# A change to a kernel

A Trainium2 kernel in raw Bass. Each change is traced through the code before it is run; then its result is given, and at the end why.

## The inputs

From the reference program:

~~~python
kernel_name = 'mk_cond_resid_d4_seqx_r8_14c954'
~~~

The reference program's inputs, by name, type and shape:

~~~text
x: float32 [32, 32, 512]
itok_Bx16_0_63: int32 [32, 16]
itok_B_207_1644: int32 [32]
itok_B_2_6: int32 [32]
itok_B_0_23: int32 [32]
itok_B_0_7: int32 [32]
L0_cond_Wq: float32 [4096, 512]
L0_cond_Wk: float32 [1024, 512]
L0_cond_Wv: float32 [1024, 512]
L0_cond_Wo: float32 [512, 4096]
L0_cond_q_norm_w: float32 [128]
L0_cond_k_norm_w: float32 [128]
L0_cond_k_cache: float32 [64, 32, 8, 128]
L0_cond_v_cache: float32 [64, 32, 8, 128]
L1_cond_W_gate: float32 [1376, 512]
L1_cond_W_up: float32 [1376, 512]
L1_cond_W_down: float32 [512, 1376]
L1_cond_A_gate: float32 [1, 16, 16, 512]
L1_cond_B_gate: float32 [1, 16, 1376, 16]
L1_cond_A_up: float32 [1, 16, 16, 512]
L1_cond_B_up: float32 [1, 16, 1376, 16]
L1_cond_A_down: float32 [1, 16, 16, 1376]
L1_cond_B_down: float32 [1, 16, 512, 16]
L2_cond_W: float32 [512, 512]
L2_cond_b: float32 [512]
L2_cond_lora_As: float32 [32, 512, 16]
L2_cond_lora_Bs: float32 [32, 16, 512]
L3_cond_W: float32 [512, 512]
L3_cond_Wr: float32 [8, 512]
L3_cond_A: float32 [8, 16, 512]
L3_cond_B: float32 [8, 512, 16]
~~~

## The kernel

This version passes the check below. Parts that the changes do not touch are left out, as marked.

~~~python
from contextlib import ExitStack
import numpy as np
import concourse.bass as bass
from concourse import mybir
from concourse.alu_op_type import AluOpType as ALU
ACT = mybir.ActivationFunctionType
AX = mybir.AxisListType
F32 = mybir.dt.float32
I32 = mybir.dt.int32
P = 128
B, S, HID = 32, 32, 512
TOK = B * S
TILES = TOK // P
SEQ_PER_TILE = P // S
KT = HID // P
D = 128
HQ, HK = 32, 8
REP = HQ // HK
HALVES = 2
HKH = HK // HALVES
HQH = HQ // HALVES
PAGES, PSIZE, NPP = 64, 32, 16
L = PSIZE * NPP
CHUNKS = L // P
KEYS = L + P
STEPS = HALVES * TILES
PAIRS = SEQ_PER_TILE * HKH
BLOCKS = REP * HKH // 4 + 2
# ... lines 29 to 32 left out
F = 1376
FT = -(-F // P)
FLAST = F - (FT - 1) * P
RANK = 16
SEQ_PER_GROUP = P // RANK
GROUPS = B // SEQ_PER_GROUP
GTOK = TOK // GROUPS
E3 = 8
AR = E3 * RANK + E3
NTOK = 512
# ... lines 43 to 65 left out
        np.arange(0, D, 2, dtype=np.float32) / np.float32(D))).astype(np.float32)
# ... lines 67 to 90 left out
def build(nc, t):
    with ExitStack() as whole:
        def sem(name):
            return whole.enter_context(nc.semaphore(name))
        def sb(scope, name, shape, dt=F32):
            return scope.enter_context(nc.sbuf_tensor(name, shape, dt))
        def ps(scope, name, shape, dt=F32):
            return scope.enter_context(nc.psum_tensor(name, shape, dt))
# ... lines 99 to 104 stand in the diff
        wo = sb(att, "wo", [P, HQH, HID])
        xt = sb(att, "xt", [P, KT, P])
        qT = sb(att, "qT", [P, 2, HKH, SEQ_PER_TILE, P])
        kTn = sb(att, "kTn", [P, 2, HKH, P])
        vN = sb(att, "vN", [P, 2, HKH, D])
        kc = sb(att, "kc", [P, 2, NPP, HKH * PSIZE])
        vc = sb(att, "vc", [P, 2, CHUNKS, HKH * D])
        probs = sb(att, "probs", [P, 2, KEYS])
        pT = sb(att, "pT", [P, 2, KEYS])
        oT = sb(att, "oT", [P, HQH, P])
# ... lines 115 to 120 stand in the diff
        sink = sb(att, "sink", [P, TILES, D])
        sq = sb(att, "sq", [P, 512])
        tq = sb(att, "tq", [P, 512])
# ... lines 124 to 137 stand in the diff
        mm = ps(att, "mm", [P, MM_BANKS, 512])
        seqtok_i = sq[:, 0:TILES].bitcast(I32)
        pos = sq[:, TILES:2 * TILES]
# ... lines 141 to 172 stand in the diff
            return pool_[:, a:a + n]
        w2 = carve(KT * HID).rearrange("p (k h) -> p k h", k=KT)
        a2 = carve(B * KT * RANK).rearrange("p (g k c) -> p g k c", g=GROUPS, k=KT)
        b2 = carve(GROUPS * HID).rearrange("p (g h) -> p g h", g=GROUPS)
        bias2 = carve(KT)
        w3 = carve(KT * HID).rearrange("p (k h) -> p k h", k=KT)
        ar3 = carve(KT * AR).rearrange("p (k c) -> p k c", k=KT)
        b3 = carve(HID)
        lang_i = carve(TILES).bitcast(I32)
        assert off[0] <= 2 * GROUPS * F
        off[0] = 0
        pool_ = act_t[:].rearrange("p f t -> p (f t)")
        lang = carve(TILES)
        route = [carve(TILES * E3).rearrange("p (t e) -> p t e", t=TILES) for _ in range(8)]
        route1 = [carve(TILES) for _ in range(8)]
        hg = carve(TILES * P).rearrange("p (t c) -> p t c", t=TILES)
        hgT = carve(TILES * P).rearrange("p (t c) -> p t c", t=TILES)
        xnat = carve(TILES * HID).rearrange("p (t h) -> p t h", t=TILES)
        res = carve(TILES * HID).rearrange("p (t h) -> p t h", t=TILES)
        const_in = sem("const_in")
        setup_in = sem("setup_in")
        table_in = sem("table_in")
        xt_in = sem("xt_in")
# ... lines 196 to 202 stand in the diff
        block_done = sem("block_done")
        squared = sem("squared")
        summed = sem("summed")
        var_made = sem("var_made")
# ... lines 207 to 210 left out
        roped = sem("roped")
        turned = sem("turned")
# ... lines 213 to 215 left out
        scored = sem("scored")
# ... lines 217 to 224 left out
        pool_went_on = sem("pool_went_on")
        pt_read = sem("pt_read")
        pv_done = sem("pv_done")
# ... lines 228 to 231 left out
        ad_in = sem("ad_in")
        bd_in = sem("bd_in")
        a2_in = sem("a2_in")
        agu_spread = sem("agu_spread")
        ad_spread = sem("ad_spread")
        a2_spread = sem("a2_spread")
        bgu_in = sem("bgu_in")
        agu_in = sem("agu_in")
        wd_in = sem("wd_in")
        wf_in = [sem(f"wf_in{j}") for j in range(2)]
        bf_in = [sem(f"bf_in{j}") for j in range(2)]
        l23_in = sem("l23_in")
        ids_in = sem("ids_in")
        y_turned = sem("y_turned")
        xa_made = sem("xa_made")
        low_done = sem("low_done")
        low_made = sem("low_made")
        gu_done = sem("gu_done")
# ... lines 250 to 268 left out
        def spread_group(raw, group, g, n):
            return (group.rearrange("p k (b r) -> p k b r", b=SEQ_PER_GROUP),
                    raw[:, SEQ_PER_GROUP * g:SEQ_PER_GROUP * (g + 1)].rearrange("p b (k r) -> p k b r", k=n))
        block = whole.enter_context(nc.Block())
        @block.sync
        def _(sp):
            def load_w(n, half):
                sp.dma_start(wqkv[:, n], t["wqkv"][half, n]).then_inc(w_in[n], 16)
            def load_wo(half):
                sp.dma_start(wo[:], t["wo"][half]).then_inc(wo_in, 16)
# ... lines 279 to 295 stand in the diff
            sp.dma_start(ident[:], t["const"][:, C_IDENT:C_IDENT + P]).then_inc(const_in, 16)
            sp.dma_start(keyno[:], t["const"][:, C_KEY:C_KEY + L]).then_inc(const_in, 16)
            sp.dma_start(other[:].rearrange("p a b -> p (a b)"),
                         t["const"][:, C_OTHER:C_OTHER + SEQ_PER_TILE * P]).then_inc(const_in, 16)
            for n in range(1, BLOCKS):
                load_w(n, 0)
# ... lines 302 to 307 stand in the diff
            gather(1, 0, 1)
            with sp.Fori(1, 14) as pair:
                for j in range(2):
                    gather_when_free(2 * pair + j, 0, j)
            for n in range(BLOCKS):
                if n == 4:
                    gather_when_free(28, 0, 0)
                sp.wait_ge(block_done, BLOCKS * (TILES - 1) + n + 1)
                load_w(n, 1)
            for b in range(29, B):
                gather_when_free(b, 0, b % 2)
            for b in range(2):
# ... lines 320 to 401 stand in the diff
            sp.wait_ge(out_sent, 16 * TILES)
        L23_ALL = 16 * (6 + B)
        @block.tensor
        def _(pe):
            def project(n, part, tile, half1):
                b, before = bank_use("block", n, tile=tile)
# ... lines 408 to 415 left out
                if part == 1:
                    last.then_inc(block_done, 1)
            def turn(m, tile):
                b, before = bank_use("turn", m, tile=tile)
                pe.wait_ge(roped, 5 * tile + m + 1)
# ... lines 421 to 423 left out
                last.then_inc(turned, 1)
            def scores(s, k, par):
                b, g = k // HKH, k % HKH
                pe.wait_ge(masked, PAIRS * s + k)
# ... lines 428 to 434 stand in the diff
            def turn_probs(s, k):
                pe.wait_ge(normed, PAIRS * s + k + 1)
                pe.wait_ge(pt_read, PAIRS * s + k)
                for c in range(KEYS // P):
                    last = nc.tensor.transpose(pt_ps[:, c * P:(c + 1) * P], probs[:, k % 2, c * P:(c + 1) * P], ident[:])
                last.then_inc(probs_turned, 1)
            def values(s, k, par):
# ... lines 442 to 447 stand in the diff
                if k == 0:
                    pe.wait_ge(v_read, s + 1)
                nc.tensor.matmul(o_ps[:, 0:P], vN[:, par, g, :], pT[:, k % 2, L:KEYS],
                                 start=False, stop=True).then_inc(pv_done, 1)
# ... lines 452 to 479 left out
            pe.sem_inc(probs_turned, 2)
# ... lines 481 to 495 left out
            pe.wait_ge(y_added, STEPS)
            for tile in range(TILES):
                for k in range(KT):
                    last = nc.tensor.transpose(bank[:, tile, k * P:(k + 1) * P], y[:, tile, k * P:(k + 1) * P], ident[:])
                last.then_inc(y_turned, 1)
            pe.wait_ge(agu_spread, 2 * GROUPS)
            pe.wait_ge(xa_made, TILES)
            for w in range(2):
                for g in range(GROUPS):
                    o = bank[:, 2 * w + g // 2, GTOK * (g % 2):GTOK * (g % 2) + GTOK]
                    for k in range(KT):
                        last = nc.tensor.matmul(o, a_gu[:, w, g, k, :],
# ... lines 508 to 535 stand in the diff
                for f in range(FT):
                    m = P if f < FT - 1 else FLAST
                    last = nc.tensor.matmul(bank[:, g // 2, GTOK * (g % 2):GTOK * (g % 2) + GTOK],
                                            a_d[0:m, g, f, :],
                                            act_t[0:m, f, GTOK * g:GTOK * (g + 1)], start=(f == 0), stop=(f == FT - 1))
                if g % 2 == 1:
                    last.then_inc(low_done, 1)
            pe.wait_ge(wd_in, 16)
            pe.wait_ge(bd_in, 16 * B)
# ... lines 545 to 559 left out
            pe.wait_ge(l23_in, L23_ALL)
            pe.wait_ge(a2_spread, GROUPS)
# ... lines 562 to 612 left out
        def _(act):
            def square(n, tile):
                b, _ = bank_use("block", n, tile=tile)
                act.wait_ge(block_done, BLOCKS * tile + n + 1)
# ... lines 617 to 619 left out
            def read_v(tile, par):
                b, _ = bank_use("block", 5, tile=tile)
                act.wait_ge(block_done, BLOCKS * tile + 6)
# ... lines 623 to 625 left out
                act.sem_inc(bank_free[b], 1)
            def read_turned(m, tile, par):
                b, _ = bank_use("turn", m, tile=tile)
                act.wait_ge(turned, 5 * tile + m + 1)
# ... lines 630 to 633 left out
                else:
                    nc.scalar.copy(kTn[:, par].rearrange("p h t -> p (h t)"), mm[:, b]).then_inc(turn_read, 1)
                act.wait_ge(turn_read, 5 * tile + m + 1)
                act.sem_inc(bank_free[b], 1)
            def exps(s, k):
                act.wait_ge(masked, PAIRS * s + k + 1)
                nc.scalar.activation(probs[:, k % 2], probs[:, k % 2], ACT.Exp, bias=minv[:, k % 2:k % 2 + 1],
                                     scale=-1.0, accum_out=psum_[:, k % 2:k % 2 + 1]).then_inc(exped, 1)
            def read_o(s, k):
                b, g = k // HKH, k % HKH
                act.wait_ge(pv_done, PAIRS * s + k + 1)
# ... lines 645 to 648 left out
            def read_pt(s, k):
                act.wait_ge(probs_turned, 2 + PAIRS * s + k + 1)
                nc.scalar.copy(pT[:, k % 2], pt_ps[:, 0:KEYS]).then_inc(pt_read, 1)
            def load_xt(tile):
                act.wait_ge(block_done, BLOCKS * tile)
# ... lines 654 to 676 left out
                    if k == 12 and load:
                        load_xt(s + 2)
            act.sem_inc(o_free, 1)
            act.sem_inc(oT_free, 1)
# ... lines 681 to 686 stand in the diff
            nc.scalar.activation(sin_t, red[:], ACT.Sin).then_inc(setup_a, 1)
            act.wait_ge(setup_v, 18)
            nc.scalar.activation(cos_t, trig[:], ACT.Sin).then_inc(setup_a, 1)
            act.wait_ge(tables_made, 1)
# ... lines 691 to 699 left out
            exps(0, 1)
            read_pt(0, 0)
            with act.Fori(0, STEPS // 2 - 1) as i:
                step(2 * i, 0)
# ... lines 704 to 712 stand in the diff
                               bank[:, tile].rearrange("p (k t) -> p k t", k=KT)).then_inc(xa_made, 1)
            def silu(f, j, m):
                for n in range(2):
                    act.wait_ge(gu_done, 4 * f + 2 * n + 1)
                    i = 2 * f + n
                    if not isinstance(f, int) or i >= 2:
                        act.wait_ge(act_made, i - 1)
                    nc.scalar.activation(gated[0:m, n, :], bank[0:m, 4 * j + n, :], ACT.Silu).then_inc(silu_done, 1)
# ... lines 721 to 726 left out
            for tile in range(TILES):
                act.wait_ge(x_turned, tile + 1)
                nc.scalar.copy(xnat[:, tile, :], bank[:, 3 + tile % 2, :]).then_inc(xnat_made, 1)
            act.wait_ge(rv, 12)
            nc.scalar.activation(route1[3], route1[2], ACT.Exp).then_inc(ratio_done, 1)
            for h in range(2):
                act.wait_ge(hg_turned, h + 1)
                nc.scalar.copy(hgT[:, 4 * h:4 * h + 4, :], bank[:, 3 + h].rearrange("p (t c) -> p t c", t=4)).then_inc(hgt_made, 1)
        @block.vector
        def _(dve):
            def norm_rows(n, tile):
                b, _ = bank_use("block", n, tile=tile)
                i = 5 * tile + n
                dve.wait_ge(squared, i + 1)
                nc.vector.tensor_reduce(ss, sq[:].rearrange("p (h d) -> p h d", h=4), AX.X, ALU.add).then_inc(summed, 1)
                dve.wait_ge(summed, i + 1)
                nc.vector.tensor_scalar(var, ss, 1.0 / D, ATT_EPS, ALU.mult, ALU.add).then_inc(var_made, 1)
            def scale_rows(n, tile):
                b, _ = bank_use("block", n, tile=tile)
# ... lines 746 to 749 left out
                nc.vector.tensor_tensor(tq[:].rearrange("p (h d) -> p h d", h=4),
                                        mm[:, b].rearrange("p (h d) -> p h d", h=4),
                                        rstd.unsqueeze(2).to_broadcast([P, 4, D]), ALU.mult).then_inc(scaled, 1)
                dve.wait_ge(scaled, i + 1)
                dve.sem_inc(bank_free[b], 1)
            def rope_cos(n, tile):
                i = 5 * tile + n
                dve.wait_ge(roped, i)
                tab = (cosq if n < 4 else cosk)[:, bass.ds(tile % TILES, 1), :].to_broadcast([P, 4, D])
                nc.vector.tensor_tensor(rc[:].rearrange("p (h d) -> p h d", h=4),
                                        tq[:].rearrange("p (h d) -> p h d", h=4), tab, ALU.mult).then_inc(cos_done, 1)
            def make_mask(tile, b):
                i = SEQ_PER_TILE * tile + b
                col = seqlen[:, bass.ds((SEQ_PER_TILE * tile + b) % B, 1)]
                nc.vector.tensor_scalar(mask[:, b % 2, 0:L], keyno[:], col, NEG, ALU.is_ge, ALU.mult).then_inc(mask_made, 1)
                nc.vector.tensor_copy(mask[:, b % 2, L:KEYS], other[:, b, :]).then_inc(mask_made, 1)
            def mask_scores(s, k):
                b = k // HKH
                dve.wait_ge(scored, PAIRS * s + k + 1)
                if k % HKH == 0:
                    dve.wait_ge(mask_made, 2 * (SEQ_PER_TILE * s + b + 1))
                dve.wait_ge(probs_turned, PAIRS * s + k + 1)
                dve.sem_inc(vector_went_on, 1)
                nc.vector.tensor_tensor_reduce(out=probs[:, k % 2], in0=sc[:, 0:KEYS], in1=mask[:, b % 2],
                                               scale=-SCALE, scalar=BIG, op0=ALU.add, op1=ALU.min,
                                               accum_out=minv[:, k % 2:k % 2 + 1]).then_inc(masked, 1)
            def norm_probs(s, k):
                dve.wait_ge(exped, PAIRS * s + k + 1)
                nc.vector.reciprocal(rinv[:, k % 2:k % 2 + 1], psum_[:, k % 2:k % 2 + 1]).then_inc(inverted, 1)
                dve.wait_ge(inverted, PAIRS * s + k + 1)
                nc.vector.tensor_scalar(probs[:, k % 2], probs[:, k % 2], rinv[:, k % 2:k % 2 + 1], None,
                                        ALU.mult).then_inc(normed, 1)
            def add_y(s, last):
                b, _ = bank_use("out", 0, step=s, last=last)
                dve.wait_ge(out_done, s + 1)
                dve.sem_inc(oT_free, 1)
                yt = y[:, bass.ds(s % TILES, 1), :].rearrange("p o h -> p (o h)")
                nc.vector.tensor_tensor(yt, mm[:, b], yt, ALU.add).then_inc(y_added, 1)
                dve.wait_ge(y_added, s + 1)
                dve.sem_inc(bank_free[b], 1)
            def step(s, par, last=False, first=False):
                for k in range(PAIRS):
# ... lines 792 to 806 left out
                    if (k + 2) % HKH == 0:
                        b = (k + 2) // HKH + 1
                        if b < SEQ_PER_TILE:
                            dve.wait_ge(masked, PAIRS * s + k + 2)
                            make_mask(s, b)
                        elif not last:
                            dve.wait_ge(masked, PAIRS * s + k + 2)
                            make_mask(s + 1, b - SEQ_PER_TILE)
                add_y(s, last)
            n_setup = [0]
            def chain(ins):
# ... lines 818 to 824 stand in the diff
            halfd = D // 2
            a3, t3 = (x[:].rearrange("p (t f) -> p t f", t=TILES) for x in (ang, turns))
            chain(nc.vector.tensor_tensor(a3, pos.unsqueeze(2).to_broadcast([P, TILES, halfd]),
                                          freq.unsqueeze(1).to_broadcast([P, TILES, halfd]), ALU.mult))
            def reduce_angle(dst, quarter):
                chain(nc.vector.tensor_scalar(turns[:], ang[:], 1.0 / (2.0 * PI), quarter, ALU.mult, ALU.add))
                chain(nc.vector.tensor_scalar(turns[:], turns[:], ROUND, -ROUND, ALU.add, ALU.add))
                src = ang
                for part in (TWO_PI_1, TWO_PI_2, TWO_PI_3):
                    chain(nc.vector.scalar_tensor_tensor(out=dst[:], in0=turns[:], scalar=-part, in1=src[:],
# ... lines 835 to 843 left out
            for ctab, stab, w in ((cosq, sinq, wq_row), (cosk, sink, wk_row)):
                lo = w[:, 0:halfd].unsqueeze(1).to_broadcast([P, TILES, halfd])
                hi = w[:, halfd:D].unsqueeze(1).to_broadcast([P, TILES, halfd])
                chain(nc.vector.tensor_tensor(ctab[:, :, 0:halfd], c3, lo, ALU.mult))
                chain(nc.vector.tensor_tensor(ctab[:, :, halfd:D], c3, hi, ALU.mult))
                chain(nc.vector.scalar_tensor_tensor(out=stab[:, :, 0:halfd], in0=s3, scalar=-1.0, in1=hi,
# ... lines 850 to 855 stand in the diff
            make_mask(0, 0)
            make_mask(0, 1)
            for n in range(5):
                norm_rows(n, 0)
# ... lines 860 to 862 left out
            norm_probs(0, 0)
            mask_scores(0, 1)
            with dve.Fori(0, STEPS // 2 - 1) as i:
                step(2 * i, 0)
# ... lines 867 to 875 stand in the diff
                                      bank[:, tile].rearrange("p (k t) -> p k t", k=KT)).then_inc(xa_made, 1)
            own2 = own[:].unsqueeze(1).to_broadcast([P, 2, GTOK])
            def keep_own(i, src, dst, scale, done, made):
                dve.wait_ge(done, i)
                nc.vector.scalar_tensor_tensor(out=dst.rearrange("p (g t) -> p g t", g=2),
                                               in0=src.rearrange("p (g t) -> p g t", g=2), scalar=scale, in1=own2,
                                               op0=ALU.mult, op1=ALU.mult).then_inc(made, 1)
# ... lines 883 to 886 left out
            def gate_times_up(f, j, m):
                for n in range(2):
                    dve.wait_ge(gu_done, 4 * f + 2 * n + 2)
                    dve.wait_ge(silu_done, 2 * f + n + 1)
                    nc.vector.tensor_tensor(act_t[0:m, bass.ds(f, 1), NTOK * n:NTOK * (n + 1)].rearrange("p o t -> p (o t)"),
                                            gated[0:m, n, :], bank[0:m, 4 * j + 2 + n, :], ALU.mult).then_inc(act_made, 1)
# ... lines 893 to 900 left out
            for c in range(KT):
                for n in range(2):
                    i = 2 * c + n
                    dve.wait_ge(down_done, i + 1)
                    nc.vector.tensor_tensor(xB[:, c, NTOK * n:NTOK * (n + 1)], bank[:, (i + 2) % 8, :],
                                            xA[:, c, NTOK * n:NTOK * (n + 1)], ALU.add).then_inc(xb_made, 1)
            for h in range(2):
                keep_own(h + 1, bank[:, h, :], low[:, 1, NTOK * h:NTOK * (h + 1)], 2.0, low2_done, low2_made)
            dve.wait_ge(l23_in, L23_ALL)
            for c in range(KT):
                for n in range(2):
# ... lines 912 to 915 left out
                    nc.vector.scalar_tensor_tensor(out=xA[:, c, NTOK * n:NTOK * (n + 1)], in0=bank[:, (i + 2) % 8, :],
                                                   scalar=bias2[:, c:c + 1], in1=xB[:, c, NTOK * n:NTOK * (n + 1)],
                                                   op0=ALU.add, op1=ALU.add).then_inc(x2_made, 1)
# ... lines 919 to 928 left out
            m1, m2, diff, ratio, den, w1, w2_, first = route1
# ... lines 930 to 933 left out
            for tile in range(TILES):
                c0 = AR * (tile % 3) + E3 * RANK
                ins = nc.vector.scalar_tensor_tensor(out=logits[:, tile, :], in0=bias[:, tile, :], scalar=5.0,
# ... lines 937 to 949 left out
            dve.sem_inc(rv, 1)
# ... lines 951 to 966 left out
            for tile in range(TILES):
                dve.wait_ge(lin3_done, tile + 1)
                dve.wait_ge(xnat_made, tile + 1)
                nc.vector.tensor_tensor(res[:, tile, :], bank[:, 5 + tile % 3, :], xnat[:, tile, :], ALU.add).then_inc(res_made, 1)
        @block.gpsimd
        def _(pool):
            def root(i):
                pool.wait_ge(var_made, i + 1)
                nc.gpsimd.tensor_tensor(rstd, var, halfs, ALU.pow).then_inc(rstd_made, 1)
            def rope_sin(n, tile):
                i = 5 * tile + n
                half = D // 2
                pool.wait_ge(scaled, i + 1)
                pool.wait_ge(roped, i)
                pool.sem_inc(pool_went_on, 1)
# ... lines 982 to 984 left out
                tab = stab[:, bass.ds(tile % TILES, 1), :]
                nc.gpsimd.tensor_tensor(r3[:, :, 0:half], t3[:, :, half:D],
                                        tab[:, :, 0:half].to_broadcast([P, 4, half]), ALU.mult)
                nc.gpsimd.tensor_tensor(r3[:, :, half:D], t3[:, :, 0:half],
                                        tab[:, :, half:D].to_broadcast([P, 4, half]), ALU.mult).then_inc(sin_done, 1)
                pool.wait_ge(sin_done, i + 1)
# ... lines 991 to 1004 stand in the diff
                    nc.gpsimd.tensor_copy(*spread_group(a_d_raw, a_d[:, h * GROUPS // 2 + g], g, FT)).then_inc(ad_spread, 1)
            pool.wait_ge(a2_in, 16 * B)
            for g in range(GROUPS):
                nc.gpsimd.tensor_copy(*spread_group(a2_raw, a2[:, g], g, KT)).then_inc(a2_spread, 1)
def kernel(**inputs):
    import numpy as _np
    import concourse.bacc as _bacc
    from concourse import mybir as _mybir
    from concourse.bass_utils import run_bass_kernel_spmd as _run
    a = {k: _np.asarray(v) for k, v in inputs.items()}
    x = a["x"].reshape(TOK, HID)
    def by_k(w):
        return w.T.reshape(-1, P, w.shape[0]).transpose(1, 0, 2)
# ... lines 1018 to 1022 left out
    def rows_f(w):
        w = _np.pad(w, ((0, f_pad), (0, 0)))
        return w.reshape(FT, P, KT, P).transpose(0, 3, 2, 1)
    def low_rank(w, n):
        return w.reshape(w.shape[0], RANK, n, P).transpose(0, 3, 2, 1).reshape(w.shape[0], P, n * RANK)
    l1 = {k[len("L1_cond_"):]: v for k, v in a.items() if k.startswith("L1_cond_")}
    seq = a["itok_B_207_1644"]
    arrays = {
        "x": x.reshape(TILES, P, HID).transpose(1, 0, 2),
        "xt": x.reshape(TILES, P, KT, P).transpose(0, 3, 2, 1),
        "wqkv": wqkv,
# ... lines 1034 to 1040 stand in the diff
        "qnorm": _np.broadcast_to(a["L0_cond_q_norm_w"][None, :], (P, D)),
# ... lines 1042 to 1050 stand in the diff
        "w2": by_k(a["L2_cond_W"]),
        "bias2": a["L2_cond_b"].reshape(KT, P).T,
        "a2": a["L2_cond_lora_As"].reshape(B, KT, P, RANK).transpose(0, 2, 1, 3).reshape(B, P, KT * RANK),
        "b2": a["L2_cond_lora_Bs"],
        "w3": by_k(a["L3_cond_W"]),
        "ar3": by_k(_np.concatenate([a["L3_cond_A"].reshape(E3 * RANK, HID), a["L3_cond_Wr"]])),
        "b3": a["L3_cond_B"].transpose(0, 2, 1).reshape(E3 * RANK, HID),
# ... lines 1058 to 1064 stand in the diff
    build(nc, t)
    r = _run(nc, [arrays], core_ids=[0])
    return r.results[0]["out"].transpose(1, 0, 2).reshape(B, S, HID)
~~~

## The check

Each version is built for the chip and then run in the instruction-level simulator with its race detector on. The run must end, and the outputs must be finite and agree with the reference within bounds. A version can fail by a data race, a semaphore race, a deadlock, NaN or inf, wrong values, a read of memory that it has not written, or a refusal by the build. The simulator fills memory that was never written with NaN and refuses most reads of bytes that still belong to an earlier tile.

## Change 1, to the kernel above

~~~diff
--- before.py
+++ after.py
@@ -99,6 +99,7 @@
         ident = sb(whole, "ident", [P, P])
         own = sb(whole, "own", [P, GTOK])
         small = sb(whole, "small", [P, 2 * E3])
+        ids = sb(whole, "ids", [1, 2 * B], I32)
         y = sb(whole, "y", [P, TILES, HID])
         att = ExitStack()
         wqkv = sb(att, "wqkv", [P, BLOCKS, KT, 512])
@@ -115,6 +116,15 @@
         mask = sb(att, "mask", [P, 2, KEYS])
         keyno = sb(att, "keyno", [P, L])
         other = sb(att, "other", [P, SEQ_PER_TILE, P])
+        rows = sb(att, "rows", [P, 80])
+        seqlen_i = rows[:, 0:B].bitcast(I32)
+        seqlen = rows[:, B:2 * B]
+        minv, psum_, rinv = rows[:, 64:66], rows[:, 66:68], rows[:, 68:70]
+        rows2 = sb(att, "rows2", [P, 16])
+        ss, var, rstd, halfs = (rows2[:, 4 * j:4 * j + 4] for j in range(4))
+        table = sb(att, "table", [B, NPP], I32)
+        vrow = sb(att, "vrow", [P, HALVES * B, CHUNKS], I32)
+        vrow_now = sb(att, "vrow_now", [P, 2, CHUNKS], I32)
         cosq = sb(att, "cosq", [P, TILES, D])
         sinq = sb(att, "sinq", [P, TILES, D])
         cosk = sb(att, "cosk", [P, TILES, D])
@@ -124,14 +134,6 @@
         rc = sb(att, "rc", [P, 512])
         rs = sb(att, "rs", [P, 512])
         qn = sb(att, "qn", [P, 512])
-        rows = sb(att, "rows", [P, 80])
-        seqlen_i = rows[:, 0:B].bitcast(I32)
-        seqlen = rows[:, B:2 * B]
-        minv, psum_, rinv = rows[:, 64:66], rows[:, 66:68], rows[:, 68:70]
-        ss, var, rstd, halfs = rows[:, 70:74], None, None, None
-        rows2 = sb(att, "rows2", [P, 12])
-        var, rstd, halfs = rows2[:, 0:4], rows2[:, 4:8], rows2[:, 8:12]
-        table = sb(att, "table", [B, NPP], I32)
         sc = ps(att, "sc", [P, 1024])
         pt_ps = ps(att, "pt_ps", [P, 1024])
         o_ps = ps(att, "o_ps", [P, 512])
@@ -141,32 +143,37 @@
         freq = sq[:, 64:128]
         step_ = sq[:, 128:129]
         wq_row, wk_row = sq[:, 129:129 + D], sq[:, 129 + D:129 + 2 * D]
+        vpage_i = probs[:, 0, 512:KEYS].bitcast(I32)
+        vpage = probs[:, 1, 512:KEYS]
         ang, turns, red, trig = tq, rc, rs, qn
         sin_t, cos_t = probs[:, 0, 0:512], probs[:, 1, 0:512]
         att.close()
         rest = ExitStack()
+        b_gu = sb(rest, "b_gu", [P, GROUPS, 2, F])
+        w_f0 = sb(rest, "w_f0", [P, 2, KT, P])
+        sb(rest, "gap0", [P, 256])
         xA = sb(rest, "xA", [P, KT, TOK])
         act_t = sb(rest, "act_t", [P, FT, TOK])
-        n_a = 2 * B * KT * RANK
-        a_gu_raw = act_t[:].rearrange("p f t -> p (f t)")[:, 0:n_a].rearrange("p (w b c) -> p w b c", w=2, b=B)
-        a_gu = act_t[:].rearrange("p f t -> p (f t)")[:, n_a:2 * n_a].rearrange(
-            "p (w g k c) -> p w g k c", w=2, g=GROUPS, k=KT)
-        b_gu = sb(rest, "b_gu", [P, 2, GROUPS, F])
         a_d = sb(rest, "a_d", [P, GROUPS, FT, SEQ_PER_GROUP * RANK])
-        b_d = sb(rest, "b_d", [P, GROUPS, HID])
         w_d = sb(rest, "w_d", [P, FT, HID])
         low = sb(rest, "low", [P, 2, TOK])
-        w_f = sb(rest, "w_f", [P, 2, 2, KT, P])
-        b_f = sb(rest, "b_f", [P, 2, 2, GROUPS, P])
-        gated = sb(rest, "gated", [P, 2, NTOK])
-        ids = sb(rest, "ids", [1, 2 * B], I32)
+        sb(rest, "gap1", [P, 1664])
+        a_gu = sb(rest, "a_gu", [P, 2, GROUPS, KT, SEQ_PER_GROUP * RANK])
+        a_gu_raw = sb(rest, "a_gu_raw", [P, B, 2, KT * RANK])
+        w_f1 = sb(rest, "w_f1", [P, 2, KT, P])
+        w_f = (w_f0, w_f1)
         bank = ps(rest, "bank", [P, 8, 512])
         rest.close()
         xB = y[:].rearrange("p t h -> p (t h)").rearrange("p (k t) -> p k t", k=KT)
         a_d_raw = y[:].rearrange("p t h -> p (t h)")[:, 0:B // 2 * FT * RANK].rearrange("p (b c) -> p b c", b=B // 2)
-        a2_raw = w_f[:].rearrange("p j w k m -> p (j w k m)").rearrange("p (b c) -> p b c", b=B)
+        flat = a_gu[:].rearrange("p w g k c -> p (w g k c)")
+        b_d = flat[:, 0:GROUPS * HID].rearrange("p (g h) -> p g h", g=GROUPS)
+        a2_raw = flat[:, GROUPS * HID:GROUPS * HID + B * KT * RANK].rearrange("p (b c) -> p b c", b=B)
+        flat = a_gu_raw[:].rearrange("p b w c -> p (b w c)")
+        b_f = flat[:, 0:4 * GROUPS * P].rearrange("p (j g w m) -> p j g w m", j=2, g=GROUPS, w=2)
+        gated = flat[:, 4 * GROUPS * P:4 * GROUPS * P + 2 * NTOK].rearrange("p (n t) -> p n t", n=2)
         off = [0]
-        pool_ = b_gu[:].rearrange("p w g f -> p (w g f)")
+        pool_ = b_gu[:].rearrange("p g w f -> p (g w f)")
         def carve(n):
             a = off[0]
             off[0] += n
@@ -196,7 +203,10 @@
         y_in = sem("y_in")
         w_in = [sem(f"w_in{n}") for n in range(BLOCKS)]
         wo_in = sem("wo_in")
-        kv_in = [sem(f"kv_in{j}") for j in range(2)]
+        k_in = [sem(f"k_in{j}") for j in range(2)]
+        v_in = [sem(f"v_in{j}") for j in range(2)]
+        vrow_made = sem("vrow_made")
+        vrow_ready = sem("vrow_ready")
         setup_v = sem("setup_v")
         setup_a = sem("setup_a")
         tables_made = sem("tables_made")
@@ -279,17 +289,20 @@
             def gather(b, half, parity):
                 _, pages = nc.values_load_multi_w_load_instructions(
                     bass.at_runtime_partition(table[0:1, :], b), engines=(mybir.EngineType.SP,),
-                    min_val=0, max_val=PAGES - 1)
+                    min_val=0, max_val=PAGES - 1,
+                    skip_runtime_bounds_check_because="block tables hold page numbers")
                 for j, page in enumerate(pages):
                     sp.dma_start(kc[:, parity, j, :],
                                  t["kcache"][half, bass.ds(page, 1)].rearrange("o d k -> (o d) k")
-                                 ).then_inc(kv_in[parity], 16)
-                    sp.dma_start(vc[PSIZE * (j % 4):PSIZE * (j % 4) + PSIZE, parity, j // 4, :],
-                                 t["vcache"][half, bass.ds(page, 1)].rearrange("o k d -> (o k) d")
-                                 ).then_inc(kv_in[parity], 16)
+                                 ).then_inc(k_in[parity], 16)
             def gather_when_free(b, half, parity):
-                sp.wait_ge(pv_done, HKH * (B * half + b - 1))
+                sp.wait_ge(scored, HKH * (B * half + b - 1))
                 gather(b, half, parity)
+            def adapters(first, count, most):
+                _, found = nc.values_load_multi_w_load_instructions(
+                    ids[0:1, bass.ds(first, count)], engines=(mybir.EngineType.SP,), min_val=0, max_val=most,
+                    skip_runtime_bounds_check_because="adapter numbers are below the adapters' count")
+                return found
             sp.dma_start(table[:], t["table"]).then_inc(table_in, 16)
             sp.dma_start(xt[:], t["xt"][0]).then_inc(xt_in, 16)
             load_w(0, 0)
@@ -302,6 +315,8 @@
             sp.wait_ge(table_in, 16)
             gather(0, 0, 0)
             load_wo(0)
+            sp.dma_start(ids[:], t["ids"]).then_inc(ids_in, 16)
+            sp.wait_ge(ids_in, 16)
             sp.dma_start(own[:], t["const"][:, C_OWN:C_OWN + GTOK]).then_inc(const_in, 16)
             sp.dma_start(small[:], t["const"][:, C_EXPERT:C_EXPERT + 2 * E3]).then_inc(const_in, 16)
             sp.dma_start(y[:], t["x"]).then_inc(y_in, 16)
@@ -320,82 +335,78 @@
                 gather_when_free(b, 1, b)
             sp.wait_ge(out_done, TILES)
             load_wo(1)
-            with sp.Fori(1, B // 2) as pair:
+            with sp.Fori(1, B // 2 - 1) as pair:
                 for j in range(2):
                     gather_when_free(2 * pair + j, 1, j)
+            sp.wait_ge(turned, 5 * STEPS)
+            with sp.Fori(0, GROUPS) as g:
+                for j, r in enumerate(adapters(g * SEQ_PER_GROUP, SEQ_PER_GROUP, 15)):
+                    sp.dma_start(a_gu_raw[:, bass.ds(g * SEQ_PER_GROUP + j, 1)].rearrange("p o w c -> p (o w c)"),
+                                 t["a_gu"][bass.ds(r, 1)].rearrange("o p c -> (o p) c")).then_inc(agu_in, 16)
+            for b in range(B - 2, B):
+                gather_when_free(b, 1, b % 2)
+            def load_f(f, j):
+                sp.dma_start(w_f[j][:].rearrange("p w k m -> p (w k m)"),
+                             t["w_gu"][bass.ds(f, 1)].rearrange("o p c -> (o p) c")).then_inc(wf_in[j], 16)
+            def spread_f(f, j, m):
+                sp.dma_start(b_f[:, j, :, :, 0:m].rearrange("p g w m -> p (g w) m"),
+                             b_gu[:, :, :, bass.ds(f * P, m)].rearrange("p g w m -> p (g w) m")
+                             ).then_inc(bf_in[j], 16)
+            sp.wait_ge(block_done, BLOCKS * STEPS)
+            load_f(0, 0)
+            load_f(1, 1)
+            with sp.Fori(0, GROUPS) as g:
+                for j, r in enumerate(adapters(g * SEQ_PER_GROUP, SEQ_PER_GROUP, 15)):
+                    sp.dma_start(b_gu[RANK * j:RANK * j + RANK, bass.ds(g, 1)].rearrange("p o w f -> p (o w f)"),
+                                 t["b_gu"][bass.ds(r, 1)].rearrange("o p c -> (o p) c")).then_inc(bgu_in, 16)
+            sp.wait_ge(bgu_in, 16 * B)
+            sp.wait_ge(agu_spread, 2 * GROUPS)
+            spread_f(0, 0, P)
+            spread_f(1, 1, P)
             sp.wait_ge(out_done, STEPS)
             sp.wait_ge(y_added, STEPS)
             sp.wait_ge(o_free, STEPS * PAIRS + 1)
-            sp.wait_ge(roped, 5 * STEPS)
-            sp.dma_start(ids[:], t["ids"]).then_inc(ids_in, 16)
-            sp.wait_ge(ids_in, 16)
-            id1 = t["a_gu"]
-            with sp.Fori(0, B) as b:
-                r = sp.value_load(ids[0:1, bass.ds(b, 1)], min_val=0, max_val=15)
-                for w in range(2):
-                    sp.dma_start(a_gu_raw[:, w, bass.ds(b, 1)].rearrange("p o c -> p (o c)"),
-                                 id1[w, bass.ds(r, 1)].rearrange("o p c -> (o p) c")
-                                 ).then_inc(agu_in, 16)
+            sp.dma_start(w_d[:], t["w_d"]).then_inc(wd_in, 16)
+            def load_a_d(h):
+                with sp.Fori(0, GROUPS // 2) as g:
+                    for j, r in enumerate(adapters(g * SEQ_PER_GROUP + h * (B // 2), SEQ_PER_GROUP, 15)):
+                        sp.dma_start(a_d_raw[:, bass.ds(g * SEQ_PER_GROUP + j, 1)].rearrange("p o c -> p (o c)"),
+                                     t["a_d"][bass.ds(r, 1)].rearrange("o p c -> (o p) c")).then_inc(ad_in, 16)
+            sp.wait_ge(y_turned, TILES)
+            load_a_d(0)
+            sp.wait_ge(low_done, 4)
             with sp.Fori(0, GROUPS) as g:
-                for j in range(SEQ_PER_GROUP):
-                    r = sp.value_load(ids[0:1, bass.ds(g * SEQ_PER_GROUP + j, 1)], min_val=0, max_val=15)
-                    for w in range(2):
-                        sp.dma_start(b_gu[RANK * j:RANK * j + RANK, w, bass.ds(g, 1)].rearrange("p o f -> p (o f)"),
-                                     t["b_gu"][w, bass.ds(r, 1)].rearrange("o p c -> (o p) c")
-                                     ).then_inc(bgu_in, 16)
-            def load_f(f, j, m):
-                for w in range(2):
-                    sp.dma_start(w_f[:, j, w], t["w_gu"][w, bass.ds(f, 1)].rearrange("o p k m -> (o p) k m")
-                                 ).then_inc(wf_in[j], 16)
-            def spread_f(f, j, m):
-                for w in range(2):
-                    sp.dma_start(b_f[:, j, w, :, 0:m], b_gu[:, w, :, bass.ds(f * P, m)]).then_inc(bf_in[j], 16)
-            load_f(0, 0, P)
-            load_f(1, 1, P)
-            sp.wait_ge(bgu_in, 16 * 2 * B)
-            spread_f(0, 0, P)
-            spread_f(1, 1, P)
-            sp.dma_start(w_d[:], t["w_d"]).then_inc(wd_in, 16)
-            for h in range(2):
-                if h == 0:
-                    sp.wait_ge(y_turned, TILES)
-                else:
-                    sp.wait_ge(ad_spread, GROUPS // 2)
-                with sp.Fori(0, B // 2) as b:
-                    r = sp.value_load(ids[0:1, bass.ds(b + h * (B // 2), 1)], min_val=0, max_val=15)
-                    sp.dma_start(a_d_raw[:, bass.ds(b, 1)].rearrange("p o c -> p (o c)"),
-                                 t["a_d"][bass.ds(r, 1)].rearrange("o p c -> (o p) c")).then_inc(ad_in, 16)
-            with sp.Fori(0, GROUPS) as g:
-                for j in range(SEQ_PER_GROUP):
-                    r = sp.value_load(ids[0:1, bass.ds(g * SEQ_PER_GROUP + j, 1)], min_val=0, max_val=15)
+                for j, r in enumerate(adapters(g * SEQ_PER_GROUP, SEQ_PER_GROUP, 15)):
                     sp.dma_start(b_d[RANK * j:RANK * j + RANK, bass.ds(g, 1)].rearrange("p o f -> p (o f)"),
                                  t["b_d"][bass.ds(r, 1)].rearrange("o p c -> (o p) c")).then_inc(bd_in, 16)
-            with sp.Fori(1, FT // 2) as i:
-                for j in range(2):
-                    sp.wait_ge(gu_done, 4 * (2 * i + j - 1))
-                    load_f(2 * i + j, j, P)
-                    spread_f(2 * i + j, j, P)
-            sp.wait_ge(gu_done, 4 * (FT - 2))
-            load_f(FT - 1, 0, FLAST)
-            spread_f(FT - 1, 0, FLAST)
+            def next_f(f, j, m):
+                sp.wait_ge(gu_done, 4 * (f - 1))
+                load_f(f, j)
+                spread_f(f, j, m)
+            next_f(2, 0, P)
+            next_f(3, 1, P)
+            sp.wait_ge(ad_spread, GROUPS // 2)
+            load_a_d(1)
+            with sp.Fori(0, GROUPS) as g:
+                for j, r in enumerate(adapters(g * SEQ_PER_GROUP + B, SEQ_PER_GROUP, 31)):
+                    sp.dma_start(a2_raw[:, bass.ds(g * SEQ_PER_GROUP + j, 1)].rearrange("p o c -> p (o c)"),
+                                 t["a2"][bass.ds(r, 1)].rearrange("o p c -> (o p) c")).then_inc(a2_in, 16)
+            with sp.Fori(2, FT // 2) as i:
+                next_f(2 * i, 0, P)
+                next_f(2 * i + 1, 1, P)
+            next_f(FT - 1, 0, FLAST)
             for j in range(2):
-                sp.wait_ge(bf_in[j], 32 * ((FT + 1 - j) // 2))
+                sp.wait_ge(bf_in[j], 16 * ((FT + 1 - j) // 2))
             sp.dma_start(w2, t["w2"]).then_inc(l23_in, 16)
             sp.dma_start(bias2, t["bias2"]).then_inc(l23_in, 16)
+            with sp.Fori(0, GROUPS) as g:
+                for j, r in enumerate(adapters(g * SEQ_PER_GROUP + B, SEQ_PER_GROUP, 31)):
+                    sp.dma_start(b2[RANK * j:RANK * j + RANK, bass.ds(g, 1)].rearrange("p o f -> p (o f)"),
+                                 t["b2"][bass.ds(r, 1)].rearrange("o p c -> (o p) c")).then_inc(l23_in, 16)
             sp.dma_start(w3, t["w3"]).then_inc(l23_in, 16)
             sp.dma_start(ar3, t["ar3"]).then_inc(l23_in, 16)
             sp.dma_start(b3, t["b3"]).then_inc(l23_in, 16)
             sp.dma_start(lang_i, t["lang"]).then_inc(l23_in, 16)
-            sp.wait_ge(gu_done, 4 * FT)
-            with sp.Fori(0, B) as b:
-                r = sp.value_load(ids[0:1, bass.ds(b + B, 1)], min_val=0, max_val=31)
-                sp.dma_start(a2_raw[:, bass.ds(b, 1)].rearrange("p o c -> p (o c)"),
-                             t["a2"][bass.ds(r, 1)].rearrange("o p c -> (o p) c")).then_inc(a2_in, 16)
-            with sp.Fori(0, GROUPS) as g:
-                for j in range(SEQ_PER_GROUP):
-                    r = sp.value_load(ids[0:1, bass.ds(g * SEQ_PER_GROUP + j + B, 1)], min_val=0, max_val=31)
-                    sp.dma_start(b2[RANK * j:RANK * j + RANK, bass.ds(g, 1)].rearrange("p o f -> p (o f)"),
-                                 t["b2"][bass.ds(r, 1)].rearrange("o p c -> (o p) c")).then_inc(l23_in, 16)
             for tile in range(TILES):
                 sp.wait_ge(res_made, tile + 1)
                 sp.dma_start(t["out"][:, tile, :], res[:, tile, :]).then_inc(out_sent, 16)
@@ -428,7 +439,7 @@
                 if k == 0:
                     pe.wait_ge(turn_read, 5 * (s + 1))
                 if g == 0:
-                    pe.wait_ge(kv_in[b % 2], 16 * 2 * NPP * (2 * s + b // 2 + 1))
+                    pe.wait_ge(k_in[b % 2], 16 * NPP * (2 * s + b // 2 + 1))
                 q = qT[:, par, g, b, :]
                 nc.tensor.matmul(sc[:, 0:L], q, kc[:, b % 2, :, PSIZE * g:PSIZE * g + PSIZE], start=True, stop=True)
                 nc.tensor.matmul(sc[:, L:KEYS], q, kTn[:, par, g, :], start=True, stop=True).then_inc(scored, 1)
@@ -442,6 +453,8 @@
                 b, g = k // HKH, k % HKH
                 pe.wait_ge(pt_read, PAIRS * s + k + 1)
                 pe.wait_ge(o_free, PAIRS * s + k + 1)
+                if g == 0:
+                    pe.wait_ge(v_in[b % 2], 16 * CHUNKS * (2 * s + b // 2 + 1))
                 for c in range(CHUNKS):
                     nc.tensor.matmul(o_ps[:, 0:P], vc[:, b % 2, c, D * g:D * g + D],
                                      pT[:, k % 2, c * P:(c + 1) * P], start=(c == 0), stop=False)
@@ -508,28 +521,29 @@
                                                 xA[:, k, GTOK * g:GTOK * (g + 1)], start=(k == 0), stop=(k == KT - 1))
                     if g % 2 == 1:
                         last.then_inc(low_done, 1)
-            def gate_up(f, j, m):
-                pe.wait_ge(wf_in[j], 32 * ((f + 2 - j) // 2) if isinstance(f, int) else 16 * (f + 2 - j))
-                pe.wait_ge(bf_in[j], 32 * ((f + 2 - j) // 2) if isinstance(f, int) else 16 * (f + 2 - j))
+            def gate_up(pair, j, m):
+                pe.wait_ge(wf_in[j], 16 * (pair + 1))
+                pe.wait_ge(bf_in[j], 16 * (pair + 1))
+                f = 2 * pair + j
                 for n in range(2):
                     for w in range(2):
                         o = bank[0:m, 4 * j + 2 * w + n, :]
-                        if not isinstance(f, int) or f >= 2:
+                        if not isinstance(pair, int) or pair >= 1:
                             pe.wait_ge(act_made, 2 * (f - 2) + n + 1)
                         for k in range(KT):
-                            nc.tensor.matmul(o, w_f[:, j, w, k, 0:m], xA[:, k, NTOK * n:NTOK * (n + 1)],
+                            nc.tensor.matmul(o, w_f[j][:, w, k, 0:m], xA[:, k, NTOK * n:NTOK * (n + 1)],
                                              start=(k == 0), stop=False)
                         for g in range(2 * n, 2 * n + 2):
-                            last = nc.tensor.matmul(o[:, GTOK * (g % 2):GTOK * (g % 2) + GTOK], b_f[:, j, w, g, 0:m],
+                            last = nc.tensor.matmul(o[:, GTOK * (g % 2):GTOK * (g % 2) + GTOK], b_f[:, j, g, w, 0:m],
                                                     low[:, w, GTOK * g:GTOK * (g + 1)], start=False, stop=(g == 2 * n + 1))
                         last.then_inc(gu_done, 1)
             pe.wait_ge(low_made, 4)
-            for f in range(2):
-                gate_up(f, f, P)
+            gate_up(0, 0, P)
+            gate_up(0, 1, P)
             with pe.Fori(1, FT // 2) as i:
-                gate_up(2 * i, 0, P)
-                gate_up(2 * i + 1, 1, P)
-            gate_up(FT - 1, 0, FLAST)
+                gate_up(i, 0, P)
+                gate_up(i, 1, P)
+            gate_up(FT // 2, 0, FLAST)
             pe.wait_ge(act_made, 2 * FT)
             pe.wait_ge(ad_spread, GROUPS)
             for g in range(GROUPS):
@@ -681,6 +695,7 @@
             act.dma_start(seqlen_i, t["seqlen"]).then_inc(setup_in, 16)
             act.dma_start(seqtok_i, t["seqtok"]).then_inc(setup_in, 16)
             act.dma_start(sq[:, 64:64 + D // 2 + 1], t["const"][:, C_FREQ:C_FREQ + D // 2 + 1]).then_inc(setup_in, 16)
+            act.dma_start(vpage_i, t["vpages"]).then_inc(setup_in, 16)
             act.dma_start(wq_row, t["qnorm"]).then_inc(setup_in, 16)
             act.dma_start(wk_row, t["knorm"]).then_inc(setup_in, 16)
             act.wait_ge(setup_v, 11)
@@ -704,9 +719,6 @@
                 step(2 * i + 1, 1)
             step(STEPS - 2, 0, load=False)
             step(STEPS - 1, 1, last=True, load=False)
-            act.wait_ge(agu_in, 16 * 2 * B)
-            for g in range(GROUPS):
-                nc.scalar.copy(*spread_group(a_gu_raw[:, 1], a_gu[:, 1, g], g, KT)).then_inc(agu_spread, 1)
             for tile in range(0, TILES, 2):
                 act.wait_ge(y_turned, tile + 1)
                 nc.scalar.copy(xA[:, :, tile * P:(tile + 1) * P],
@@ -818,7 +830,7 @@
                 n_setup[0] += 1
                 ins.then_inc(setup_v, 1)
                 dve.wait_ge(setup_v, n_setup[0])
-            dve.wait_ge(setup_in, 16 * 5)
+            dve.wait_ge(setup_in, 16 * 6)
             chain(nc.vector.tensor_copy(seqlen, seqlen_i))
             chain(nc.vector.tensor_copy(pos, seqtok_i))
             chain(nc.vector.tensor_scalar(pos, pos, step_, None, ALU.add))
@@ -850,6 +862,11 @@
                                                      op0=ALU.mult, op1=ALU.mult))
                 chain(nc.vector.tensor_tensor(stab[:, :, halfd:D], s3, lo, ALU.mult))
             chain(nc.vector.memset(halfs, -0.5))
+            chain(nc.vector.tensor_copy(vpage, vpage_i))
+            chain(nc.vector.tensor_scalar(vpage, vpage, float(PSIZE), step_, ALU.mult, ALU.add))
+            for half in range(HALVES):
+                chain(nc.vector.tensor_scalar(vrow[:, B * half:B * (half + 1)].rearrange("p b c -> p (b c)"), vpage,
+                                              float(half * PAGES * PSIZE), None, ALU.add))
             dve.sem_inc(tables_made, 1)
             dve.wait_ge(const_in, 16 * 5)
             dve.wait_ge(y_in, 16)
@@ -867,9 +884,6 @@
                 step(2 * i + 1, 1)
             step(STEPS - 2, 0)
             step(STEPS - 1, 1, last=True)
-            dve.wait_ge(agu_in, 16 * 2 * B)
-            for g in range(GROUPS):
-                nc.vector.tensor_copy(*spread_group(a_gu_raw[:, 0], a_gu[:, 0, g], g, KT)).then_inc(agu_spread, 1)
             for tile in range(1, TILES, 2):
                 dve.wait_ge(y_turned, tile + 1)
                 nc.vector.tensor_copy(xA[:, :, tile * P:(tile + 1) * P],
@@ -991,14 +1005,44 @@
                 pool.wait_ge(cos_done, i + 1)
                 pool.wait_ge(turned, i)
                 nc.gpsimd.tensor_tensor(qn[:], rc[:], rs[:], ALU.add).then_inc(roped, 1)
+            def gather_v(c, parity):
+                if isinstance(c, int) and c < 2:
+                    nc.gpsimd.tensor_copy(vrow_now[:, parity], vrow[:, c]).then_inc(vrow_ready, 1)
+                else:
+                    pool.wait_ge(pv_done, HKH * (c - 1))
+                    pool.wait_ge(v_in[parity], 16 * CHUNKS * ((c - parity) // 2) if isinstance(c, int) else
+                                 8 * CHUNKS * (c - parity))
+                    pool.sem_inc(pool_went_on, 1)
+                    nc.gpsimd.tensor_copy(vrow_now[:, parity],
+                                          vrow[:, bass.ds(c, 1)].rearrange("p o c -> p (o c)")).then_inc(vrow_ready, 1)
+                pool.wait_ge(vrow_ready, c + 1)
+                pool.sem_inc(pool_went_on, 1)
+                for i in range(CHUNKS):
+                    nc.gpsimd.indirect_dma_start(
+                        out=vc[:, parity, i, :], out_offset=None, in_=t["vcache"],
+                        in_offset=bass.IndirectOffsetOnAxis(ap=vrow_now[:, parity, i:i + 1].bitcast(mybir.dt.uint32), axis=0)
+                    ).then_inc(v_in[parity], 16)
             pool.wait_ge(tables_made, 1)
+            gather_v(0, 0)
             for n in range(5):
                 root(n)
                 rope_sin(n, 0)
+                if n == 0:
+                    gather_v(1, 1)
             with pool.Fori(1, STEPS) as tile:
                 for n in range(5):
                     root(5 * tile + n)
                     rope_sin(n, tile)
+                    if n in (0, 2):
+                        gather_v(SEQ_PER_TILE * tile - 2 + n // 2, n // 2)
+                for j in range(2):
+                    gather_v(SEQ_PER_TILE * tile + j, j)
+            for j in range(2):
+                gather_v(HALVES * B - 2 + j, j)
+            pool.wait_ge(agu_in, 16 * B)
+            for w in range(2):
+                for g in range(GROUPS):
+                    nc.gpsimd.tensor_copy(*spread_group(a_gu_raw[:, :, w], a_gu[:, w, g], g, KT)).then_inc(agu_spread, 1)
             for h in range(2):
                 pool.wait_ge(ad_in, 16 * (B // 2) * (h + 1))
                 for g in range(GROUPS // 2):
@@ -1034,7 +1078,10 @@
         "wo": wo.T.reshape(HALVES, HQH, D, HID).transpose(0, 2, 1, 3),
         "kcache": a["L0_cond_k_cache"].reshape(PAGES, PSIZE, HALVES, HKH, D).transpose(2, 0, 4, 3, 1).reshape(
             HALVES, PAGES, D, HKH * PSIZE),
-        "vcache": a["L0_cond_v_cache"].reshape(PAGES, PSIZE, HALVES, HKH * D).transpose(2, 0, 1, 3),
+        "vcache": a["L0_cond_v_cache"].reshape(PAGES * PSIZE, HALVES, HKH * D).transpose(1, 0, 2).reshape(
+            HALVES * PAGES * PSIZE, HKH * D),
+        "vpages": _np.repeat(a["itok_Bx16_0_63"].reshape(B, CHUNKS, P // PSIZE), PSIZE, axis=2).transpose(2, 0, 1).reshape(
+            P, B * CHUNKS),
         "table": a["itok_Bx16_0_63"],
         "seqlen": _np.broadcast_to(seq[None, :], (P, B)),
         "seqtok": _np.repeat(seq, S).reshape(TILES, P).T,
@@ -1042,9 +1089,9 @@
         "knorm": _np.broadcast_to(a["L0_cond_k_norm_w"][None, :], (P, D)),
         "const": constants(),
         "ids": _np.concatenate([a["itok_B_2_6"], a["itok_B_0_23"]])[None, :],
-        "w_gu": _np.stack([rows_f(l1["W_gate"]), rows_f(l1["W_up"])]),
-        "a_gu": _np.stack([low_rank(l1["A_gate"][0], KT), low_rank(l1["A_up"][0], KT)]),
-        "b_gu": _np.stack([l1["B_gate"][0].transpose(0, 2, 1), l1["B_up"][0].transpose(0, 2, 1)]),
+        "w_gu": _np.stack([rows_f(l1["W_gate"]), rows_f(l1["W_up"])], axis=2).reshape(FT, P, 2 * KT * P),
+        "a_gu": _np.concatenate([low_rank(l1["A_gate"][0], KT), low_rank(l1["A_up"][0], KT)], axis=2),
+        "b_gu": _np.concatenate([l1["B_gate"][0].transpose(0, 2, 1), l1["B_up"][0].transpose(0, 2, 1)], axis=2),
         "w_d": _np.pad(l1["W_down"].T, ((0, f_pad), (0, 0))).reshape(FT, P, HID).transpose(1, 0, 2),
         "a_d": low_rank(_np.pad(l1["A_down"][0], ((0, 0), (0, 0), (0, f_pad))), FT),
         "b_d": l1["B_down"][0].transpose(0, 2, 1),
@@ -1058,7 +1105,7 @@
         "lang": _np.repeat(a["itok_B_0_7"], S).reshape(TILES, P).T,
     }
     arrays = {f"in_{k}": _np.ascontiguousarray(v) for k, v in arrays.items()}
-    nc = _bacc.Bacc("TRN2", target_bir_lowering=False, num_devices=1, dynamic_dma_scratch_size=1024)
+    nc = _bacc.Bacc("TRN2", target_bir_lowering=False, num_devices=1, dynamic_dma_scratch_size=3072)
     t = {k[3:]: nc.dram_tensor(k, v.shape, _mybir.dt.from_np(v.dtype), kind="ExternalInput").ap()
          for k, v in arrays.items()}
     t["out"] = nc.dram_tensor("out", (P, TILES, HID), F32, kind="ExternalOutput").ap()
~~~

### Trace

1. Inventory, in the diff's order.
- `ids` moves to `whole`. `rows`, `rows2` and `table` move; `vrow` and `vrow_now` are new; `vpage` aliases `probs`.
- The `rest` layout is rebuilt: `b_gu` becomes [P, g, w, f], `w_f` is split, and `a_gu`, `a_gu_raw` and two gaps are added. `b_d` and `a2_raw` alias `a_gu`; `b_f` and `gated` alias `a_gu_raw`; `pool_` is still `b_gu`.
- `kv_in` becomes `k_in` and `v_in`; `vrow_made` and `vrow_ready` are new.
- SP: gathers load K only, behind `scored`. The adapter loads are reordered, `a2` among them, which now precedes the main `next_f` loop.
- PE: waits on `k_in` and `v_in`; `gate_up(pair, j, m)`.
- ACT: a `vpage_i` load, and its `a_gu` spread is removed. DVE: row-number setup, and its spread is removed.
- Pool: `gather_v`, and all `a_gu` spreads.
- Host: new array layouts; DMA scratch goes from 1024 to 3072.

2. Space, in bytes per partition. For `rest`: 44032 (`b_gu`) + 4096 + 1024 + 16384 (`xA`) + 45056 (`act_t`) + 22528 + 22528 + 8192 + 6656 + 16384 + 16384 + 4096 = 207360. For `whole`: 512 + 1024 + 64 + 256 + 16384 = 18240. The sum is 225600, and 229376 - 3072 = 226304 if the scratch is bytes per partition. It fits, by somewhat less than 704.

3. Aliasing of the early loads. `wqkv` is 6*4*512*4 = 49152 bytes, and `b_gu` + `w_f0` + `gap0` is exactly 49152. Do those loads hit live weights? `sp.wait_ge(block_done, BLOCKS * STEPS)` precedes them, so every projection has finished. `w_f1` starts at 203264, above the end of `att` (about 197100).
`a_gu_raw` (186880 to 203264) covers `sq` through `qn`. `sp.wait_ge(turned, 5 * STEPS)` means the last transpose of `qn` is complete, hence the last rope too. `a_gu` covers the cos and sin tables, whose last readers come before `roped`. These close.

4. Row numbers. `vpage` has 640 - 512 = 128 columns = B*CHUNKS. Page*32 + `step_`, plus 2048 for half 1, indexes the 4096 rows of the new `vcache`. `setup_in` counts six ACT loads and DVE waits for `16 * 6`. `step_` sits in `sq`; the chain ends before `tables_made`, for which ACT waits. It is read intact.

5. `gather_v` by hand. Before the loop c = 0, 1. Tile 1 gives 2, 3, 4, 5; tile 8 gives 30 to 33; tile 15 gives 58 to 61; then 62, 63. `vrow_ready` reaches c+1 each time. For c = 2, `pv_done >= 4` means sequence 0 has been consumed, and `v_in[0] >= 32*2 = 64` means the prior gather landed, so `vrow_now` is free. PE waits `16 * CHUNKS * (2s + b//2 + 1)`: 64 for sequence 0, 128 for sequence 2. The counts match.
Could Pool's wait between rope n = 0 and n = 1 deadlock with PE or DVE? At tile t it needs `pv_done` 16(t-1)+4. Where step t-1 places block 1 is in left-out lines, so this cannot be decided here.

6. K gathers. `kc` is read only by `scores`, and `scored >= 4*(b-1)` covers sequence b-2. Half 1 stops at b = 29 before the `turned` wait. b = 29 itself needs `scored` 240, the end of step 14's scores. By the printed counts no later gather feeds tile 15's turns, so no cycle appears there.

7. Feed-forward loads. `spread_f(0, 0, P)` writes `b_f` over `a_gu_raw` after `agu_spread` 8, when all raw reads are finished. `b_d` (2048 floats) and `a2_raw` (2048) fill `a_gu`'s 4096 exactly, after `low_done` 4, PE's last read of `a_gu`. `next_f(f)` waits `gu_done` 4(f-1): f = 2 waits 4, f = 3 waits 8, f = 10 waits 36. `bf_in` ends at 96 and 80, matching 16*6 and 16*5. The host stack and concatenation orders match `w_f`, `a_gu_raw` and `b_gu`.

8. Removed waits. The old SP code held the `a2` loads behind `sp.wait_ge(gu_done, 4 * FT)`, and also after both `bf_in` waits. The new code issues them right after `load_a_d(1)`, before `with sp.Fori(2, FT // 2) as i:`. Is the target of the load safe? `a2_raw` lies in `a_gu`, which is dead, so the DMA itself is fine.

9. What does `a2_in` release? Pool's last lines are `pool.wait_ge(a2_in, 16 * B)` and then `nc.gpsimd.tensor_copy(*spread_group(a2_raw, a2[:, g], g, KT))`. The destination is `a2 = carve(B * KT * RANK)` with `pool_ = b_gu[:].rearrange("p g w f -> p (g w f)")`. `w2` takes floats 0 to 2047 and `a2` takes 2048 to 4095.
In `b_gu` those are g=0, w=1, f 672 to 1375 (float 2048 - 1376 = 672) and g=1, w=0, f 0 to 1343. They are live B-adapter columns.

10. Who still reads them? `spread_f` for f = 4 to 10 reads `b_gu[:, :, :, bass.ds(f * P, m)]` for every g and w. At f = 4 that is g=1, w=0, columns 512 to 639, floats 3264 to 3391, inside `a2`. At f = 6 the g=0, w=1 columns 768 to 895 are inside as well.
Those DMAs are issued after the `a2` loads, each behind `gu_done` 12, 16, up to 36. Pool's chain holds only `ad_in` 512 and `a2_in` 512, neither of which depends on `gu_done` 12 or on the later `bf_in` values.

11. Might an earlier Pool wait supply the order? The preceding Pool code is the `ad_spread` loop on `ad_in`, whose second half needs only `ad_spread` 2 and SP having passed `next_f(3)` (`gu_done` 8). That orders Pool after the issue of spread 3 at most, and not even after its completion: the Trainium skill's DMA page says a DMA has landed only once its full semaphore count has arrived, and Pool waits on no `bf_in`. Nothing orders the copies against spreads 4 to 10. The old order was `bf_in` complete, `gu_done` 44, load, copy; the move broke it.

12. The other carvings. `w2`, `b2`, `w3` and the rest are still issued after the `bf_in` waits, so only `a2` escaped. `gated` is written only after `gu_done`, hence after `bf_in`. The a2 region has no second protection.

13. Weighing. Pool's write of `a2` into `b_gu` is unordered with the later `spread_f` reads on every schedule, since no semaphore chain joins them. Seven spreads over long matmul groups remain when the 32 small loads finish, so wrong values would probably follow too, but the race detector should meet the conflict first. The unseen interleaving of step 5 is only a possible deadlock. The forecast is a data race on `b_gu`.

Verdict before the run: it fails with a data race (chance of passing: 4 in 100).

### Result

The version failed with a data race.

~~~text
RaceCondition: Single-core race (core 0)
WRITE(b_gu) without proper synchronization with prior op READ(b_gu) that updates bf_in0 to 48, but this WRITE only waited on bf_in0 >= 32. The prior op is SDMA packets on HWDGE queue of SP (qSPDynamicHW) engines 0,1,2,3,4,5,6,7,8,9,10,11,12,13,14,15 (#1217 on engine 0).
Prior Instruction I-2750 :  SP DMACopy out=[dt.float32@a_gu_raw_set:[[4096, 128], [128, 8], [1, 128]]] in=[dt.float32@b_gu_set:R[SP_tmp_2748][[11008, 128], [1376, 8], [1, 128]]] queue=qSPDynamicHW mode=Copy oob_is_err=True cce_op=AluOpType.bypass single_packet=False ant_dge_precooked=False  update:S[bf_in0]+=16
Current Instruction I-7745 :  PL TensorCopy out=[dt.float32@b_gu_set+3072:[[11008, 128], [1, 512]]] in=[dt.float32@a_gu_set+3072:[[4096, 128], [16, 4], [64, 8], [1, 16]]]  update:S[a2_spread]++1
~~~

## Trying a fix

Steps 9 to 11 found it: Pool's `a2_spread` copy writes `b_gu` from float 3072, while `spread_f` for f = 4, whose read raises `bf_in0` to 48, is covered only to 32. Pool must wait for both final `bf_in` counts; the early `a2` load can stay.

~~~diff
--- before.py
+++ after.py
@@ -1049,4 +1049,6 @@
                     nc.gpsimd.tensor_copy(*spread_group(a_d_raw, a_d[:, h * GROUPS // 2 + g], g, FT)).then_inc(ad_spread, 1)
             pool.wait_ge(a2_in, 16 * B)
+            for j in range(2):
+                pool.wait_ge(bf_in[j], 16 * ((FT + 1 - j) // 2))
             for g in range(GROUPS):
                 nc.gpsimd.tensor_copy(*spread_group(a2_raw, a2[:, g], g, KT)).then_inc(a2_spread, 1)
~~~

The waits are for 96 and 80, the totals of six and five spreads, so every read of `b_gu` precedes the copies. All `ad_spread` increments come earlier on Pool, and the printed gate matmuls need no `a2_spread`, so no cycle appears. The counts are final, and space is unchanged. The other `b_gu` carvings are already loaded behind these counts. What remains is a fault hidden later in the run or in left-out lines. Chance of passing: 90 in 100.

The patched version passed the check.

The run confirms that Pool's two waits remove the reported race and bring no deadlock; the patched version was not run on a chip. The patch cures the fault: `a2` stays loaded early, and given up is only any overlap of Pool's `a2` copies with the last spreads. The SP `a2` loads, put back behind SP's own `bf_in` waits, are another place to mend, at the price of that part of the change.

## Why change 1 failed

The deciding rule comes from the code's semaphore chain and, for completion, from the DMA page: a full count means that the data has landed, so every spread's read is over. Before the change, `sp.wait_ge(gu_done, 4 * FT)` and SP's `bf_in` waits protected the copies. A chip could be harmed too (not run): no semaphore joined the copies to the later spreads, so `b_f` could receive `a2` values in place of adapter columns.

The trace in hindsight. The cause was reached in steps 8 to 11. One statement is false: step 11 says that Pool is ordered after "the issue of spread 3 at most, and not even after its completion". The DMA page makes each semaphore increment a strongly ordered write, landing after every earlier write of that engine. The spreads and the `a2` loads span 128 partitions, hence 16 engines, so a full `a2_in` implies that spreads 2 and 3 landed. The message agrees for spread 2: `bf_in0 >= 32`. Step 5's deadlock doubt rested on left-out lines; the patched version keeps those lines and ends, as it keeps step 2's conditional margin, which built.

To carry over. When a load is moved earlier, list every wait it stood behind, then follow its semaphore to the instruction it releases and check that instruction's destination for aliased bytes that are still being read or written.
